# A change to a kernel

A Trainium2 kernel in Tile. Each change is traced through the code before it is run; then its result is given, and at the end why.

## The inputs

From the reference program:

~~~python
kernel_name = 'mk_seq_preln_d1_jaxref_r4_29c9e0'
_drawn_inputs = setup_inputs
def setup_inputs(seed: int=0):
    np.random.seed(seed)
    _w = jnp.asarray
    def _L0_attn_setup():
        import jax, jax.numpy as jnp
        import numpy as np
        NUM_HEADS = 16
        def _l2_normalize_complex(z):
            n = jnp.sqrt(jnp.sum(jnp.abs(z) ** 2, axis=-1, keepdims=True))
            return z / n
        key = jax.random.key(seed)
        k1, k2, k3, k4 = jax.random.split(key, 4)
        B, S, D = (4, 1024, 512)
        scale = 1.0 / np.sqrt(D)
        return {'x': jax.random.normal(k1, (B, S, D), dtype=jnp.float32), 'W_q': jax.random.normal(k2, (D, D), dtype=jnp.float32) * scale, 'W_kv': jax.random.normal(k3, (D, D), dtype=jnp.float32) * scale, 'W_o': jax.random.normal(k4, (D, D), dtype=jnp.float32) * scale}
    _L0_attn_in = _L0_attn_setup()
    def _L0_ffn_setup():
        import jax, jax.numpy as jnp
        import numpy as np
        B, S, H, I = (1, 64, 512, 1536)
        def _quantized_matmul(x, w, scale):
            wq = w.astype(jnp.float8_e4m3fn).astype(x.dtype)
            y = jnp.einsum('bsi,io->bso', x, wq)
            return y * scale
        key = jax.random.key(seed)
        ks = jax.random.split(key, 7)
        return {'x': jax.random.normal(ks[0], (B, S, H), dtype=jnp.float32), 'gate_w': jax.random.normal(ks[1], (H, I), dtype=jnp.float32) * 0.02, 'up_w': jax.random.normal(ks[2], (H, I), dtype=jnp.float32) * 0.02, 'down_w': jax.random.normal(ks[3], (I, H), dtype=jnp.float32) * 0.02, 'gate_scale': jax.random.uniform(ks[4], (I,), dtype=jnp.float32, minval=0.5, maxval=1.5), 'up_scale': jax.random.uniform(ks[5], (I,), dtype=jnp.float32, minval=0.5, maxval=1.5), 'down_scale': jax.random.uniform(ks[6], (H,), dtype=jnp.float32, minval=0.5, maxval=1.5)}
    _L0_ffn_in = _L0_ffn_setup()
    _d = {'L0_attn_x': _L0_attn_in['x'], 'L0_attn_W_q': _L0_attn_in['W_q'], 'L0_attn_W_kv': _L0_attn_in['W_kv'], 'L0_attn_W_o': _L0_attn_in['W_o'], 'L0_ffn_gate_w': _L0_ffn_in['gate_w'], 'L0_ffn_up_w': _L0_ffn_in['up_w'], 'L0_ffn_down_w': _L0_ffn_in['down_w'], 'L0_ffn_gate_scale': _L0_ffn_in['gate_scale'], 'L0_ffn_up_scale': _L0_ffn_in['up_scale'], 'L0_ffn_down_scale': _L0_ffn_in['down_scale']}
    _x0 = _d['L0_attn_x']
    _d['L0_attn_x'] = jax.random.normal(jax.random.fold_in(jax.random.key(seed), 1), (4, 512, 512), dtype=_x0.dtype)
    del _x0
    return _d
def setup_inputs(seed=0):
    import zlib
    import numpy as np
    out = dict(_drawn_inputs(seed))
    spreads = {}
    factors = {}
    for name, (base, spread) in spreads.items():
        noise = np.random.default_rng([zlib.crc32(name.encode()), seed]).standard_normal(out[name].shape)
        drawn = base * np.exp(spread * noise) if base else spread * noise
        out[name] = jnp.asarray(drawn.astype(out[name].dtype))
    for name, factor in factors.items():
        out[name] = (out[name] * factor).astype(out[name].dtype)
    return out
~~~

## The kernel

This version passes the check below.

~~~python
from contextlib import ExitStack
import concourse.bass as bass
import concourse.tile as tile
from concourse import mybir
from concourse._compat import with_exitstack
F32 = mybir.dt.float32
I32 = mybir.dt.int32
F32R = mybir.dt.float32r
AF = mybir.ActivationFunctionType
ALU = mybir.AluOpType
AX = mybir.AxisListType
PSUM = bass.MemoryType.PSUM
P = 128
HD = 32
HK = HD // 2
EPS = 1e-5
E4M3_MIN_NORMAL = 2.0**-6
E4M3_OVERFLOW = 464.0
ROUNDER = 1.5 * 2.0**20
DOWN = 2.0**-40
HUGE = 3.0e38
@with_exitstack
def tile_fft_attention_then_fp8_ffn(
    ctx: ExitStack,
    tc: tile.TileContext,
    x: bass.AP,
    w_q: bass.AP,
    w_kv: bass.AP,
    w_oT: bass.AP,
    gate_w: bass.AP,
    up_w: bass.AP,
    down_w: bass.AP,
    gate_scale: bass.AP,
    up_scale: bass.AP,
    down_scale: bass.AP,
    tables: bass.AP,
    out: bass.AP,
):
    nc = tc.nc
    B, S, D = x.shape
    FF = gate_w.shape[1]
    H = D // HD
    KC = D // P
    MC = FF // P
    TC = S // P
    NB = FF // S
    const = ctx.enter_context(tc.tile_pool(name="const", bufs=1))
    big = ctx.enter_context(tc.tile_pool(name="big", bufs=7))
    work = ctx.enter_context(tc.tile_pool(name="work", bufs=2))
    ps = ctx.enter_context(tc.tile_pool(name="ps", bufs=2, space=PSUM))
    dram = ctx.enter_context(tc.tile_pool(name="dram", bufs=1, space=bass.MemoryType.DRAM))
    chunks = [(b, c) for b in range(B) for c in range(TC)]
    N = len(chunks)
    tab = const.tile([P, 5, P], F32, name="tab")
    nc.sync.dma_start(tab, tables)
    fwd, inv, tri, ones, ident = (tab[:, i, :] for i in range(5))
    xt = {}
    def load_x(i):
        b, c = chunks[i]
        t = work.tile([P, D], F32, tag="x", name=f"x_{b}_{c}", bufs=4)
        nc.sync.dma_start(t, x[b, c * P : (c + 1) * P, :])
        xt[i] = t
    def big_tile(name, dtype=F32):
        return big.tile([P, KC, D], dtype, tag="big", name=name)
    load_x(0)
    raw = []
    for i, w in enumerate((w_q, w_kv, w_oT)):
        t = big_tile(f"raw{i}")
        (nc.scalar if i == 1 else nc.sync).dma_start(t, w.rearrange("(k p) n -> p k n", p=P))
        raw.append(t)
        if i == 1:
            load_x(1)
    gus = const.tile([P, 2, MC], F32, name="gus")
    dsc = const.tile([P, D], F32, name="dsc")
    nc.scalar.dma_start(gus[:, 0, :], gate_scale)
    nc.scalar.dma_start(gus[:, 1, :], up_scale)
    nc.scalar.dma_start(dsc, down_scale.partition_broadcast(P))
    nhalf = const.tile([P, 2 * H], F32, name="nhalf")
    nc.gpsimd.memset(nhalf, -0.5)
    tri_r = const.tile([P, P], F32R, name="tri_r")
    ones_r = const.tile([P, P], F32R, name="ones_r")
    nc.vector.tensor_copy(tri_r, tri)
    nc.vector.tensor_copy(ones_r, ones)
    wg = const.tile([P, KC, FF], F32R, name="wg")
    wu = const.tile([P, KC, FF], F32R, name="wu")
    wd = const.tile([P, MC, D], F32R, name="wd")
    y_all = dram.tile([B, TC, P, D], F32, name="y_all")
    wq = big_tile("wq")
    wkv = big_tile("wkv")
    wo = big_tile("wo")
    for w, r in ((wq, raw[0]), (wkv, raw[1])):
        for i in range(KC):
            pw = ps.tile([P, D], F32, tag="acc", name="pw", bufs=4)
            for j in range(KC):
                nc.tensor.matmul(
                    pw[:, j * P : (j + 1) * P],
                    lhsT=r[:, j, i * P : (i + 1) * P],
                    rhs=fwd,
                    start=True,
                    stop=True,
                )
            nc.scalar.copy(w[:, i, :], pw)
    def fold_wo():
        for j in range(KC):
            pw = ps.tile([P, D], F32, tag="acc", name="pw", bufs=4)
            nc.tensor.matmul(pw, lhsT=inv, rhs=raw[2][:, j, :], start=True, stop=True)
            nc.scalar.copy(wo[:, j, :], pw)
    QN = 1024
    def load_block(w, n):
        t = big_tile("rawf")
        if w is down_w:
            src = w[n * KC * P : (n + 1) * KC * P, :]
        else:
            src = w[:, n * D : (n + 1) * D]
        nc.sync.dma_start(t, src.rearrange("(k p) n -> p k n", p=P))
        return t
    def quantize(dst, w):
        h = QN // D
        a, m = (work.tile([P, h, D], F32, tag="qt", name=f"qt{i}", bufs=3) for i in range(2))
        nc.scalar.activation(a, w, AF.Abs, scale=DOWN)
        nc.vector.tensor_scalar(
            m.bitcast(I32), a.bitcast(I32), 0x7F800000, None, ALU.bitwise_and
        )
        nc.gpsimd.tensor_scalar(a, a, -E4M3_OVERFLOW * DOWN, HUGE, ALU.add, ALU.mult)
        nc.vector.scalar_tensor_tensor(m, a, E4M3_MIN_NORMAL * DOWN, m, ALU.max, ALU.max)
        nc.vector.scalar_tensor_tensor(a, m, ROUNDER / DOWN, w, ALU.mult, ALU.add)
        nc.vector.scalar_tensor_tensor(dst, m, -ROUNDER / DOWN, a, ALU.mult, ALU.add)
    def quantizing():
        h = QN // D
        for n in range(NB):
            for dst, src in ((wg, gate_w), (wu, up_w), (wd, down_w)):
                t = load_block(src, n)
                for k in range(0, KC, h):
                    if src is down_w:
                        to = dst[:, n * KC + k : n * KC + k + h, :]
                    else:
                        to = dst[:, k : k + h, n * D : (n + 1) * D]
                    quantize(to, t[:, k : k + h, :])
                    yield
    def norm_transpose(src, name):
        st = work.tile([P, 6], F32, tag="st6", name=f"st_{name}")
        nc.vector.bn_stats(st, src)
        mv = work.tile([P, 2], F32, tag="mv", name=f"mv_{name}")
        nc.vector.bn_aggr(mv, st)
        rstd = work.tile([P, 1], F32, tag="rstd", name=f"rstd_{name}")
        nc.gpsimd.tensor_scalar(rstd, mv[:, 1:2], EPS, None, ALU.add)
        nc.gpsimd.tensor_tensor(rstd, rstd, nhalf[:, 0:1], ALU.pow)
        xn = work.tile([P, D], F32, tag="xn", name=f"xn_{name}")
        nc.vector.tensor_scalar(xn, src, mv[:, 0:1], rstd, ALU.subtract, ALU.mult)
        return transpose(xn, name)
    def transpose(src, name):
        pt = ps.tile([P, KC, P], F32, tag="tp", name=f"pt_{name}")
        for k in range(KC):
            nc.tensor.transpose(pt[:, k, :], src[:, k * P : (k + 1) * P], ident)
        return pt
    def heads(t):
        return t.rearrange("p (h f) -> p h f", f=HD)
    def halves(v, hi, lo):
        nc.scalar.copy(hi, v)
        nc.vector.tensor_tensor(lo, v, hi.bitcast(F32), ALU.subtract)
    qns, kns, qvs = {}, {}, {}
    def spectra(i):
        b, c = chunks[i]
        nm = f"{b}_{c}"
        if i + 2 < N:
            load_x(i + 2)
        xnT = work.tile([P, KC, P], F32, tag="T", name=f"xnT_{nm}", bufs=3)
        nc.scalar.copy(xnT, norm_transpose(xt[i], f"a{nm}"))
        spec = []
        ss = work.tile([P, 2, H], F32, tag="ss", name=f"ss_{nm}")
        for j, w in enumerate((wq, wkv)):
            pq = ps.tile([P, D], F32, tag="acc", name=f"pq{j}_{nm}", bufs=4)
            for k in range(KC):
                nc.tensor.matmul(
                    pq, lhsT=xnT[:, k, :], rhs=w[:, k, :], start=k == 0, stop=k == KC - 1
                )
            sq = work.tile([P, D], F32, tag="tmp", name=f"sq{j}_{nm}")
            nc.scalar.activation(sq, pq, AF.Square)
            nc.vector.tensor_reduce(ss[:, j, :], heads(sq), AX.X, ALU.add)
            spec.append(pq)
        rn = work.tile([P, 2, H], F32, tag="rn", name=f"rn_{nm}")
        nc.gpsimd.tensor_tensor(
            rn.rearrange("p a h -> p (a h)"),
            ss.rearrange("p a h -> p (a h)"),
            nhalf,
            ALU.pow,
        )
        qn = work.tile([P, D], F32, tag="qn", name=f"qn_{nm}")
        kn = work.tile([P, D], F32, tag="kn", name=f"kn_{nm}")
        for j, t in ((1, kn), (0, qn)):
            nc.vector.tensor_tensor(
                heads(t),
                heads(spec[j]),
                rn[:, j, :].unsqueeze(2).to_broadcast([P, H, HD]),
                ALU.mult,
            )
        kh = work.tile([P, D], F32R, tag="kh", name=f"kh_{nm}")
        kl = work.tile([P, D], F32R, tag="kl", name=f"kl_{nm}")
        halves(kn, kh, kl)
        qns[i] = qn
        kns[i] = (kn, kh, kl)
    before = {}
    def products(i):
        b, c = chunks[i]
        nm = f"{b}_{c}"
        cum = ps.tile([P, D], F32, tag="b", name=f"cum_{nm}")
        parts = [(tri_r, v) for v in kns[i][1:]]
        if c > 0:
            parts = [(ones_r, v) for v in before[i][1:]] + parts
        for n, (w, v) in enumerate(parts):
            nc.tensor.matmul(cum, lhsT=w, rhs=v, start=n == 0, stop=n == len(parts) - 1)
        if c == 0:
            before[i + 1] = kns[i]
        elif c + 1 < TC:
            s = work.tile([P, D], F32, tag="ksum", name=f"ksum_{nm}")
            nc.gpsimd.tensor_tensor(s, before[i][0], kns[i][0], ALU.add)
            sh = work.tile([P, D], F32R, tag="sh", name=f"sh_{nm}")
            sl = work.tile([P, D], F32R, tag="sl", name=f"sl_{nm}")
            halves(s, sh, sl)
            before[i + 1] = (s, sh, sl)
        qn = qns.pop(i)
        qv = work.tile([P, D], F32, tag="qv", name=f"qv_{nm}")
        cross = work.tile([P, D], F32, tag="tmp", name=f"cross_{nm}")
        qh, ch, vh, xh = heads(qn), heads(cum), heads(qv), heads(cross)
        nc.vector.tensor_tensor(qv, qn, cum, ALU.mult)
        nc.vector.tensor_tensor(xh[:, :, :HK], qh[:, :, :HK], ch[:, :, HK:], ALU.mult)
        nc.vector.tensor_tensor(xh[:, :, HK:], qh[:, :, HK:], ch[:, :, :HK], ALU.mult)
        nc.gpsimd.tensor_tensor(
            vh[:, :, 1:HK], vh[:, :, 1:HK], vh[:, :, HK + 1 :], ALU.subtract
        )
        nc.gpsimd.tensor_tensor(
            vh[:, :, HK + 1 :], xh[:, :, 1:HK], xh[:, :, HK + 1 :], ALU.add
        )
        qvs[i] = qv
    def project(i):
        b, c = chunks[i]
        nm = f"{b}_{c}"
        qvT = work.tile([P, KC, P], F32, tag="T", name=f"qvT_{nm}", bufs=3)
        nc.scalar.copy(qvT, transpose(qvs.pop(i), f"v{nm}"))
        po = ps.tile([P, D], F32, tag="b", name=f"po_{nm}")
        for k in range(KC):
            nc.tensor.matmul(
                po, lhsT=qvT[:, k, :], rhs=wo[:, k, :], start=k == 0, stop=k == KC - 1
            )
        y = work.tile([P, D], F32, tag="y", name=f"y_{nm}")
        nc.vector.tensor_tensor(y, po, xt.pop(i), ALU.add)
        nc.sync.dma_start(y_all[b, c], y)
    ys, yhs, yls = {}, {}, {}
    def load_y(b):
        ys[b] = big_tile(f"ys_{b}")
        nc.sync.dma_start(ys[b], y_all[b].rearrange("c p d -> p c d"))
    def norm_y(b, c):
        if c == 0:
            yhs[b] = big_tile(f"yh_{b}", F32R)
            yls[b] = big_tile(f"yl_{b}", F32R)
        pt = norm_transpose(ys[b][:, c, :], f"f{b}_{c}")
        s = slice(c * P, (c + 1) * P)
        halves(pt, yhs[b][:, :, s], yls[b][:, :, s])
    def ffn(b, between):
        yh, yl = yhs.pop(b), yls.pop(b)
        y = ys.pop(b)
        fused = {}
        pd = []
        for m in range(MC + 1):
            if m < MC:
                pgu = []
                for j, w in enumerate((wg, wu)):
                    p = ps.tile([P, S], F32, tag="b", name=f"gu{j}_{b}_{m}")
                    for k in range(KC):
                        for v in (yh, yl):
                            nc.tensor.matmul(
                                p,
                                lhsT=w[:, k, m * P : (m + 1) * P],
                                rhs=v[:, k, :],
                                start=k == 0 and v is yh,
                                stop=k == KC - 1 and v is yl,
                            )
                    pgu.append(p)
                g = work.tile([P, S], F32, tag="tmp", name=f"g_{b}_{m}")
                nc.scalar.activation(g, pgu[0], AF.Silu, scale=gus[:, 0, m : m + 1])
                f = work.tile([P, S], F32, tag="qn", name=f"f_{b}_{m}")
                nc.vector.scalar_tensor_tensor(
                    f, pgu[1], gus[:, 1, m : m + 1], g, ALU.mult, ALU.mult
                )
                fh = work.tile([P, S], F32R, tag="kh", name=f"fh_{b}_{m}")
                fl = work.tile([P, S], F32R, tag="kl", name=f"fl_{b}_{m}")
                halves(f, fh, fl)
                fused[m] = (fh, fl)
            if m > 0:
                for c in range(TC):
                    if m == 1:
                        pd.append(ps.tile([P, D], F32, tag="acc", name=f"pd_{b}_{c}", bufs=4))
                    for v in fused[m - 1]:
                        nc.tensor.matmul(
                            pd[c],
                            lhsT=v[:, c * P : (c + 1) * P],
                            rhs=wd[:, m - 1, :],
                            start=m == 1 and v is fused[m - 1][0],
                            stop=m == MC and v is fused[m - 1][1],
                        )
            between(m)
        for c in range(TC):
            o = work.tile([P, D], F32, tag="qv", name=f"o_{b}_{c}")
            nc.vector.tensor_tensor(o, pd[c], dsc, ALU.mult)
            nc.gpsimd.tensor_tensor(o, o, y[:, c, :], ALU.add)
            nc.sync.dma_start(out[b, c * P : (c + 1) * P, :], o)
    quants = quantizing()
    for i in range(N + 2):
        if i < N:
            spectra(i)
        if i == 0:
            fold_wo()
        if i >= 2:
            project(i - 2)
        if 1 <= i <= N:
            products(i - 1)
        next(quants, None)
        if i == N - 3:
            load_y(0)
        if i >= N - 2:
            norm_y(0, i - N + 2)
    for _ in quants:
        pass
    for b in range(B):
        def between(m, b=b):
            if b + 1 < B:
                if m == 2:
                    load_y(b + 1)
                if m >= MC - TC:
                    if m - MC + TC < TC:
                        norm_y(b + 1, m - MC + TC)
        ffn(b, between)
def _tables():
    import numpy as np
    n = np.arange(HD)[:, None]
    k = np.arange(1, HK)[None, :]
    a = 2.0 * np.pi * ((n * k) % HD) / HD
    one, alt = np.ones((HD, 1)), 1.0 - 2.0 * (n % 2)
    rt = 1.0 / np.sqrt(HD)
    fwd = np.concatenate([one * rt, np.cos(a) / 4, alt * rt, np.sin(a) / 4], axis=1)
    inv = np.concatenate([one, np.cos(a), alt, np.sin(a)], axis=1) / HD
    t = np.zeros((P, 5, P), np.float32)
    t[:, 0] = np.kron(np.eye(P // HD), fwd)
    t[:, 1] = np.kron(np.eye(P // HD), inv)
    t[:, 2] = np.triu(np.ones((P, P)))
    t[:, 3] = 1.0
    t[:, 4] = np.eye(P)
    return t
def kernel(**inputs):
    import numpy as np
    import concourse.bacc as bacc
    from concourse.bass_utils import run_bass_kernel_spmd
    def chunked(v):
        return np.ascontiguousarray(np.asarray(v).reshape(-1, P).T)
    given = {k: np.asarray(v) for k, v in inputs.items()}
    sent = {
        "x": given["L0_attn_x"],
        "w_q": given["L0_attn_W_q"],
        "w_kv": given["L0_attn_W_kv"],
        "w_oT": given["L0_attn_W_o"].T,
        "gate_w": given["L0_ffn_gate_w"],
        "up_w": given["L0_ffn_up_w"],
        "down_w": given["L0_ffn_down_w"],
        "gate_scale": chunked(given["L0_ffn_gate_scale"]),
        "up_scale": chunked(given["L0_ffn_up_scale"]),
        "down_scale": given["L0_ffn_down_scale"],
        "tables": _tables(),
    }
    nc = bacc.Bacc("TRN2", target_bir_lowering=False, num_devices=1)
    arrays, args = {}, []
    for name, a in sent.items():
        a = np.ascontiguousarray(a)
        arrays[f"in_{name}"] = a
        args.append(
            nc.dram_tensor(f"in_{name}", a.shape, mybir.dt.from_np(a.dtype), kind="ExternalInput").ap()
        )
    args.append(nc.dram_tensor("out_0", given["L0_attn_x"].shape, F32, kind="ExternalOutput").ap())
    with tile.TileContext(nc) as tc:
        tile_fft_attention_then_fp8_ffn(tc, *args)
    r = run_bass_kernel_spmd(nc, [arrays], core_ids=[0])
    return r.results[0]["out_0"]
~~~

## The check

Each version is built for the chip and then run in the instruction-level simulator with its race detector on. The run must end, and the outputs must be finite and agree with the reference within bounds. A version can fail by a data race, a semaphore race, a deadlock, NaN or inf, wrong values, a read of memory that it has not written, or a refusal by the build. The simulator fills memory that was never written with NaN and refuses most reads of bytes that still belong to an earlier tile. Tile gives a tile its slot at its first write; tiles of one tag take their slots in the order in which the code first writes them, while other ready work may be reordered; a deadlock over slots is found when the kernel is built.

## Change 1, to the kernel above

~~~diff
--- before.py
+++ after.py
@@ -44,8 +44,9 @@
     MC = FF // P
     TC = S // P
     NB = FF // S
+    ctx.enter_context(tc.manual_schedule())
     const = ctx.enter_context(tc.tile_pool(name="const", bufs=1))
-    big = ctx.enter_context(tc.tile_pool(name="big", bufs=7))
+    big = ctx.enter_context(tc.tile_pool(name="big", bufs=6))
     work = ctx.enter_context(tc.tile_pool(name="work", bufs=2))
     ps = ctx.enter_context(tc.tile_pool(name="ps", bufs=2, space=PSUM))
     dram = ctx.enter_context(tc.tile_pool(name="dram", bufs=1, space=bass.MemoryType.DRAM))
@@ -57,7 +58,7 @@
     xt = {}
     def load_x(i):
         b, c = chunks[i]
-        t = work.tile([P, D], F32, tag="x", name=f"x_{b}_{c}", bufs=4)
+        t = work.tile([P, D], F32, tag="x", name=f"x_{b}_{c}", bufs=6)
         nc.sync.dma_start(t, x[b, c * P : (c + 1) * P, :])
         xt[i] = t
     def big_tile(name, dtype=F32):
@@ -66,10 +67,10 @@
     raw = []
     for i, w in enumerate((w_q, w_kv, w_oT)):
         t = big_tile(f"raw{i}")
-        (nc.scalar if i == 1 else nc.sync).dma_start(t, w.rearrange("(k p) n -> p k n", p=P))
+        nc.sync.dma_start(t, w.rearrange("(k p) n -> p k n", p=P))
         raw.append(t)
-        if i == 1:
-            load_x(1)
+        if i < 2:
+            load_x(i + 1)
     gus = const.tile([P, 2, MC], F32, name="gus")
     dsc = const.tile([P, D], F32, name="dsc")
     nc.scalar.dma_start(gus[:, 0, :], gate_scale)
@@ -88,7 +89,7 @@
     wq = big_tile("wq")
     wkv = big_tile("wkv")
     wo = big_tile("wo")
-    for w, r in ((wq, raw[0]), (wkv, raw[1])):
+    def fold_in(w, r):
         for i in range(KC):
             pw = ps.tile([P, D], F32, tag="acc", name="pw", bufs=4)
             for j in range(KC):
@@ -100,54 +101,77 @@
                     stop=True,
                 )
             nc.scalar.copy(w[:, i, :], pw)
-    def fold_wo():
+    def fold_out(w, r):
         for j in range(KC):
             pw = ps.tile([P, D], F32, tag="acc", name="pw", bufs=4)
-            nc.tensor.matmul(pw, lhsT=inv, rhs=raw[2][:, j, :], start=True, stop=True)
-            nc.scalar.copy(wo[:, j, :], pw)
+            nc.tensor.matmul(pw, lhsT=inv, rhs=r[:, j, :], start=True, stop=True)
+            nc.scalar.copy(w[:, j, :], pw)
     QN = 1024
-    def load_block(w, n):
-        t = big_tile("rawf")
-        if w is down_w:
-            src = w[n * KC * P : (n + 1) * KC * P, :]
-        else:
-            src = w[:, n * D : (n + 1) * D]
-        nc.sync.dma_start(t, src.rearrange("(k p) n -> p k n", p=P))
-        return t
-    def quantize(dst, w):
-        h = QN // D
-        a, m = (work.tile([P, h, D], F32, tag="qt", name=f"qt{i}", bufs=3) for i in range(2))
+    QH = QN // D
+    units = []
+    for n in range(NB):
+        for dst, src in ((wg, gate_w), (wu, up_w), (wd, down_w)):
+            for k in range(0, KC, QH):
+                if src is down_w:
+                    to = dst[:, n * KC + k : n * KC + k + QH, :]
+                else:
+                    to = dst[:, k : k + QH, n * D : (n + 1) * D]
+                units.append((to, src, n, k))
+    staged = {}
+    quant = {}
+    def load_unit(u):
+        _, src, n, k = units[u]
+        if k == 0:
+            t = big_tile("rawf")
+            if src is down_w:
+                rows = src[n * KC * P : (n + 1) * KC * P, :]
+            else:
+                rows = src[:, n * D : (n + 1) * D]
+            nc.sync.dma_start(t, rows.rearrange("(k p) n -> p k n", p=P))
+            staged[u] = staged[u + 1] = t
+    def quant_abs(u):
+        if u >= len(units):
+            return
+        k = units[u][3]
+        w = staged[u][:, k : k + QH, :]
+        a = work.tile([P, QH, D], F32, tag="qa", name=f"qa_{u}")
         nc.scalar.activation(a, w, AF.Abs, scale=DOWN)
+        quant[u] = (w, a)
+    def quant_step(u):
+        if u not in quant:
+            return
+        w, a = quant[u]
+        m = work.tile([P, QH, D], F32, tag="qm", name=f"qm_{u}", bufs=1)
         nc.vector.tensor_scalar(
             m.bitcast(I32), a.bitcast(I32), 0x7F800000, None, ALU.bitwise_and
         )
         nc.gpsimd.tensor_scalar(a, a, -E4M3_OVERFLOW * DOWN, HUGE, ALU.add, ALU.mult)
-        nc.vector.scalar_tensor_tensor(m, a, E4M3_MIN_NORMAL * DOWN, m, ALU.max, ALU.max)
-        nc.vector.scalar_tensor_tensor(a, m, ROUNDER / DOWN, w, ALU.mult, ALU.add)
-        nc.vector.scalar_tensor_tensor(dst, m, -ROUNDER / DOWN, a, ALU.mult, ALU.add)
-    def quantizing():
-        h = QN // D
-        for n in range(NB):
-            for dst, src in ((wg, gate_w), (wu, up_w), (wd, down_w)):
-                t = load_block(src, n)
-                for k in range(0, KC, h):
-                    if src is down_w:
-                        to = dst[:, n * KC + k : n * KC + k + h, :]
-                    else:
-                        to = dst[:, k : k + h, n * D : (n + 1) * D]
-                    quantize(to, t[:, k : k + h, :])
-                    yield
-    def norm_transpose(src, name):
+        quant[u] = (w, a, m)
+    def quant_floor(u):
+        if u in quant:
+            _, a, m = quant[u]
+            nc.vector.scalar_tensor_tensor(m, a, E4M3_MIN_NORMAL * DOWN, m, ALU.max, ALU.max)
+    def quant_round(u):
+        if u in quant:
+            w, a, m = quant.pop(u)
+            nc.vector.scalar_tensor_tensor(a, m, ROUNDER / DOWN, w, ALU.mult, ALU.add)
+            nc.vector.scalar_tensor_tensor(
+                units[u][0], m, -ROUNDER / DOWN, a, ALU.mult, ALU.add
+            )
+    def stats(src, name):
         st = work.tile([P, 6], F32, tag="st6", name=f"st_{name}")
         nc.vector.bn_stats(st, src)
-        mv = work.tile([P, 2], F32, tag="mv", name=f"mv_{name}")
+        mv = work.tile([P, 2], F32, tag="mv", name=f"mv_{name}", bufs=3)
         nc.vector.bn_aggr(mv, st)
-        rstd = work.tile([P, 1], F32, tag="rstd", name=f"rstd_{name}")
+        rstd = work.tile([P, 1], F32, tag="rstd", name=f"rstd_{name}", bufs=3)
         nc.gpsimd.tensor_scalar(rstd, mv[:, 1:2], EPS, None, ALU.add)
         nc.gpsimd.tensor_tensor(rstd, rstd, nhalf[:, 0:1], ALU.pow)
+        return mv, rstd
+    def normed(src, mv_rstd, name):
+        mv, rstd = mv_rstd
         xn = work.tile([P, D], F32, tag="xn", name=f"xn_{name}")
         nc.vector.tensor_scalar(xn, src, mv[:, 0:1], rstd, ALU.subtract, ALU.mult)
-        return transpose(xn, name)
+        return xn
     def transpose(src, name):
         pt = ps.tile([P, KC, P], F32, tag="tp", name=f"pt_{name}")
         for k in range(KC):
@@ -155,72 +179,89 @@
         return pt
     def heads(t):
         return t.rearrange("p (h f) -> p h f", f=HD)
-    def halves(v, hi, lo):
-        nc.scalar.copy(hi, v)
-        nc.vector.tensor_tensor(lo, v, hi.bitcast(F32), ALU.subtract)
-    qns, kns, qvs = {}, {}, {}
-    def spectra(i):
-        b, c = chunks[i]
-        nm = f"{b}_{c}"
-        if i + 2 < N:
-            load_x(i + 2)
-        xnT = work.tile([P, KC, P], F32, tag="T", name=f"xnT_{nm}", bufs=3)
-        nc.scalar.copy(xnT, norm_transpose(xt[i], f"a{nm}"))
-        spec = []
-        ss = work.tile([P, 2, H], F32, tag="ss", name=f"ss_{nm}")
-        for j, w in enumerate((wq, wkv)):
-            pq = ps.tile([P, D], F32, tag="acc", name=f"pq{j}_{nm}", bufs=4)
-            for k in range(KC):
-                nc.tensor.matmul(
-                    pq, lhsT=xnT[:, k, :], rhs=w[:, k, :], start=k == 0, stop=k == KC - 1
-                )
-            sq = work.tile([P, D], F32, tag="tmp", name=f"sq{j}_{nm}")
-            nc.scalar.activation(sq, pq, AF.Square)
-            nc.vector.tensor_reduce(ss[:, j, :], heads(sq), AX.X, ALU.add)
-            spec.append(pq)
-        rn = work.tile([P, 2, H], F32, tag="rn", name=f"rn_{nm}")
+    st_x, xns, xnTs, pqs, sss, rns, qns, kns, sums, cums, qvs, qvTs, pos = (
+        {} for _ in range(13)
+    )
+    def nm(i):
+        return "%d_%d" % chunks[i]
+    def x_stats(i):
+        st_x[i] = stats(xt[i], f"a{nm(i)}")
+    def x_norm(i):
+        xns[i] = normed(xt[i], st_x.pop(i), f"a{nm(i)}")
+    def x_transpose(i):
+        pt = transpose(xns.pop(i), f"a{nm(i)}")
+        xnTs[i] = work.tile([P, KC, P], F32, tag="T", name=f"xnT_{nm(i)}", bufs=3)
+        nc.scalar.copy(xnTs[i], pt)
+    def spectrum(i, j):
+        if j == 0:
+            pqs[i] = []
+            sss[i] = work.tile([P, 2, H], F32, tag="ss", name=f"ss_{nm(i)}")
+        pq = ps.tile([P, D], F32, tag="acc", name=f"pq{j}_{nm(i)}", bufs=4)
+        w = (wq, wkv)[j]
+        for k in range(KC):
+            nc.tensor.matmul(
+                pq, lhsT=xnTs[i][:, k, :], rhs=w[:, k, :], start=k == 0, stop=k == KC - 1
+            )
+        pqs[i].append(pq)
+    def squares(i, j):
+        sq = work.tile([P, D], F32, tag="tmp", name=f"sq{j}_{nm(i)}", bufs=3)
+        nc.scalar.activation(sq, pqs[i][j], AF.Square)
+        nc.vector.tensor_reduce(sss[i][:, j, :], heads(sq), AX.X, ALU.add)
+    def norms(i):
+        rns[i] = work.tile([P, 2, H], F32, tag="rn", name=f"rn_{nm(i)}")
         nc.gpsimd.tensor_tensor(
-            rn.rearrange("p a h -> p (a h)"),
-            ss.rearrange("p a h -> p (a h)"),
+            rns[i].rearrange("p a h -> p (a h)"),
+            sss.pop(i).rearrange("p a h -> p (a h)"),
             nhalf,
             ALU.pow,
         )
-        qn = work.tile([P, D], F32, tag="qn", name=f"qn_{nm}")
-        kn = work.tile([P, D], F32, tag="kn", name=f"kn_{nm}")
-        for j, t in ((1, kn), (0, qn)):
-            nc.vector.tensor_tensor(
-                heads(t),
-                heads(spec[j]),
-                rn[:, j, :].unsqueeze(2).to_broadcast([P, H, HD]),
-                ALU.mult,
-            )
-        kh = work.tile([P, D], F32R, tag="kh", name=f"kh_{nm}")
-        kl = work.tile([P, D], F32R, tag="kl", name=f"kl_{nm}")
-        halves(kn, kh, kl)
-        qns[i] = qn
+    def scaled(i, j, t):
+        nc.vector.tensor_tensor(
+            heads(t),
+            heads(pqs[i][j]),
+            rns[i][:, j, :].unsqueeze(2).to_broadcast([P, H, HD]),
+            ALU.mult,
+        )
+    def k_scaled(i):
+        kn = work.tile([P, D], F32, tag="kn", name=f"kn_{nm(i)}", bufs=3)
+        scaled(i, 1, kn)
+        kh = work.tile([P, D], F32R, tag="kh", name=f"kh_{nm(i)}", bufs=3)
+        kl = work.tile([P, D], F32R, tag="kl", name=f"kl_{nm(i)}", bufs=3)
+        nc.scalar.copy(kh, kn)
         kns[i] = (kn, kh, kl)
-    before = {}
-    def products(i):
-        b, c = chunks[i]
-        nm = f"{b}_{c}"
-        cum = ps.tile([P, D], F32, tag="b", name=f"cum_{nm}")
+    def k_low(i):
+        kn, kh, kl = kns[i]
+        nc.vector.tensor_tensor(kl, kn, kh.bitcast(F32), ALU.subtract)
+    def q_scaled(i):
+        qns[i] = work.tile([P, D], F32, tag="qn", name=f"qn_{nm(i)}")
+        scaled(i, 0, qns[i])
+    def k_sum(i):
+        c = chunks[i][1]
+        if c == 0:
+            sums[i + 1] = kns[i]
+        elif c + 1 < TC:
+            s = work.tile([P, D], F32, tag="ksum", name=f"ksum_{nm(i)}")
+            nc.gpsimd.tensor_tensor(s, sums[i][0], kns[i][0], ALU.add)
+            sh = work.tile([P, D], F32R, tag="sh", name=f"sh_{nm(i)}")
+            sl = work.tile([P, D], F32R, tag="sl", name=f"sl_{nm(i)}")
+            nc.scalar.copy(sh, s)
+            sums[i + 1] = (s, sh, sl)
+    def k_sum_low(i):
+        if 0 < chunks[i][1] < TC - 1:
+            s, sh, sl = sums[i + 1]
+            nc.vector.tensor_tensor(sl, s, sh.bitcast(F32), ALU.subtract)
+    def running(i):
+        cum = ps.tile([P, D], F32, tag="b", name=f"cum_{nm(i)}")
         parts = [(tri_r, v) for v in kns[i][1:]]
-        if c > 0:
-            parts = [(ones_r, v) for v in before[i][1:]] + parts
+        if chunks[i][1] > 0:
+            parts = [(ones_r, v) for v in sums[i][1:]] + parts
         for n, (w, v) in enumerate(parts):
             nc.tensor.matmul(cum, lhsT=w, rhs=v, start=n == 0, stop=n == len(parts) - 1)
-        if c == 0:
-            before[i + 1] = kns[i]
-        elif c + 1 < TC:
-            s = work.tile([P, D], F32, tag="ksum", name=f"ksum_{nm}")
-            nc.gpsimd.tensor_tensor(s, before[i][0], kns[i][0], ALU.add)
-            sh = work.tile([P, D], F32R, tag="sh", name=f"sh_{nm}")
-            sl = work.tile([P, D], F32R, tag="sl", name=f"sl_{nm}")
-            halves(s, sh, sl)
-            before[i + 1] = (s, sh, sl)
-        qn = qns.pop(i)
-        qv = work.tile([P, D], F32, tag="qv", name=f"qv_{nm}")
-        cross = work.tile([P, D], F32, tag="tmp", name=f"cross_{nm}")
+        cums[i] = cum
+    def products(i):
+        qn, cum = qns.pop(i), cums.pop(i)
+        qv = work.tile([P, D], F32, tag="qv", name=f"qv_{nm(i)}")
+        cross = work.tile([P, D], F32, tag="tmp", name=f"cross_{nm(i)}", bufs=3)
         qh, ch, vh, xh = heads(qn), heads(cum), heads(qv), heads(cross)
         nc.vector.tensor_tensor(qv, qn, cum, ALU.mult)
         nc.vector.tensor_tensor(xh[:, :, :HK], qh[:, :, :HK], ch[:, :, HK:], ALU.mult)
@@ -232,30 +273,40 @@
             vh[:, :, HK + 1 :], xh[:, :, 1:HK], xh[:, :, HK + 1 :], ALU.add
         )
         qvs[i] = qv
+    def v_transpose(i):
+        pt = transpose(qvs.pop(i), f"v{nm(i)}")
+        qvTs[i] = work.tile([P, KC, P], F32, tag="T", name=f"qvT_{nm(i)}", bufs=3)
+        nc.scalar.copy(qvTs[i], pt)
     def project(i):
-        b, c = chunks[i]
-        nm = f"{b}_{c}"
-        qvT = work.tile([P, KC, P], F32, tag="T", name=f"qvT_{nm}", bufs=3)
-        nc.scalar.copy(qvT, transpose(qvs.pop(i), f"v{nm}"))
-        po = ps.tile([P, D], F32, tag="b", name=f"po_{nm}")
+        po = ps.tile([P, D], F32, tag="b", name=f"po_{nm(i)}")
+        qvT = qvTs.pop(i)
         for k in range(KC):
             nc.tensor.matmul(
                 po, lhsT=qvT[:, k, :], rhs=wo[:, k, :], start=k == 0, stop=k == KC - 1
             )
-        y = work.tile([P, D], F32, tag="y", name=f"y_{nm}")
-        nc.vector.tensor_tensor(y, po, xt.pop(i), ALU.add)
+        pos[i] = po
+    def finish(i):
+        b, c = chunks[i]
+        y = xt.pop(i)
+        nc.vector.tensor_tensor(y, pos.pop(i), y, ALU.add)
         nc.sync.dma_start(y_all[b, c], y)
-    ys, yhs, yls = {}, {}, {}
+    ys, yhs, yls, st_y = {}, {}, {}, {}
     def load_y(b):
         ys[b] = big_tile(f"ys_{b}")
         nc.sync.dma_start(ys[b], y_all[b].rearrange("c p d -> p c d"))
-    def norm_y(b, c):
+    def y_stats(b, c):
+        st_y[b, c] = stats(ys[b][:, c, :], f"f{b}_{c}")
+    def y_norm(b, c):
         if c == 0:
             yhs[b] = big_tile(f"yh_{b}", F32R)
             yls[b] = big_tile(f"yl_{b}", F32R)
-        pt = norm_transpose(ys[b][:, c, :], f"f{b}_{c}")
+        xns["y", b, c] = normed(ys[b][:, c, :], st_y.pop((b, c)), f"f{b}_{c}")
+    def y_transpose(b, c):
+        pt = transpose(xns.pop(("y", b, c)), f"f{b}_{c}")
         s = slice(c * P, (c + 1) * P)
-        halves(pt, yhs[b][:, :, s], yls[b][:, :, s])
+        hi, lo = yhs[b][:, :, s], yls[b][:, :, s]
+        nc.scalar.copy(hi, pt)
+        nc.vector.tensor_tensor(lo, pt, hi.bitcast(F32), ALU.subtract)
     def ffn(b, between):
         yh, yl = yhs.pop(b), yls.pop(b)
         y = ys.pop(b)
@@ -276,15 +327,17 @@
                                 stop=k == KC - 1 and v is yl,
                             )
                     pgu.append(p)
-                g = work.tile([P, S], F32, tag="tmp", name=f"g_{b}_{m}")
+                g = work.tile([P, S], F32, tag="tmp", name=f"g_{b}_{m}", bufs=3)
                 nc.scalar.activation(g, pgu[0], AF.Silu, scale=gus[:, 0, m : m + 1])
                 f = work.tile([P, S], F32, tag="qn", name=f"f_{b}_{m}")
                 nc.vector.scalar_tensor_tensor(
                     f, pgu[1], gus[:, 1, m : m + 1], g, ALU.mult, ALU.mult
                 )
-                fh = work.tile([P, S], F32R, tag="kh", name=f"fh_{b}_{m}")
-                fl = work.tile([P, S], F32R, tag="kl", name=f"fl_{b}_{m}")
-                halves(f, fh, fl)
+                fh = work.tile([P, S], F32R, tag="kh", name=f"fh_{b}_{m}", bufs=3)
+                fl = work.tile([P, S], F32R, tag="kl", name=f"fl_{b}_{m}", bufs=3)
+                nc.scalar.copy(fh, f)
+                between(m, 0)
+                nc.vector.tensor_tensor(fl, f, fh.bitcast(F32), ALU.subtract)
                 fused[m] = (fh, fl)
             if m > 0:
                 for c in range(TC):
@@ -298,37 +351,89 @@
                             start=m == 1 and v is fused[m - 1][0],
                             stop=m == MC and v is fused[m - 1][1],
                         )
-            between(m)
+            between(m, 1)
         for c in range(TC):
             o = work.tile([P, D], F32, tag="qv", name=f"o_{b}_{c}")
             nc.vector.tensor_tensor(o, pd[c], dsc, ALU.mult)
             nc.gpsimd.tensor_tensor(o, o, y[:, c, :], ALU.add)
             nc.sync.dma_start(out[b, c * P : (c + 1) * P, :], o)
-    quants = quantizing()
-    for i in range(N + 2):
-        if i < N:
-            spectra(i)
+    U1 = 12
+    def at(f, i, *more):
+        if 0 <= i < N:
+            f(i, *more)
+    for i in range(2):
+        x_stats(i)
+        x_norm(i)
+    x_transpose(0)
+    fold_in(wq, raw[0])
+    fold_in(wkv, raw[1])
+    for i in range(N + 3):
+        u = i - 1
+        at(spectrum, i, 0)
         if i == 0:
-            fold_wo()
-        if i >= 2:
-            project(i - 2)
-        if 1 <= i <= N:
-            products(i - 1)
-        next(quants, None)
+            fold_out(wo, raw[2])
+        if i < U1:
+            load_unit(i)
+        at(x_stats, i + 2)
         if i == N - 3:
             load_y(0)
-        if i >= N - 2:
-            norm_y(0, i - N + 2)
-    for _ in quants:
-        pass
+        yc = i - (N - 2)
+        if 0 <= yc < TC:
+            y_stats(0, yc)
+        at(finish, i - 3)
+        at(load_x, i + 3)
+        at(k_scaled, i - 1)
+        at(k_sum, i - 1)
+        at(q_scaled, i - 1)
+        at(k_low, i - 1)
+        if u < U1:
+            quant_step(u)
+        at(squares, i, 0)
+        at(spectrum, i, 1)
+        at(k_sum_low, i - 1)
+        if u < U1:
+            quant_floor(u)
+        at(squares, i, 1)
+        at(norms, i)
+        at(v_transpose, i - 2)
+        at(x_norm, i + 2)
+        if 0 <= yc < TC:
+            y_norm(0, yc)
+        at(running, i - 1)
+        at(products, i - 1)
+        at(project, i - 2)
+        at(x_transpose, i + 1)
+        if 0 <= yc < TC:
+            y_transpose(0, yc)
+        if u < U1:
+            quant_round(u)
+        if u + 1 < U1:
+            quant_abs(u + 1)
     for b in range(B):
-        def between(m, b=b):
+        def between(m, part, b=b):
+            if b == 0:
+                u = U1 + m
+                if part == 0 and u < len(units):
+                    if m == 0:
+                        load_unit(u)
+                        quant_abs(u)
+                    quant_step(u)
+                    quant_floor(u)
+                elif part == 1 and u < len(units):
+                    if u + 1 < len(units):
+                        load_unit(u + 1)
+                        quant_abs(u + 1)
+                    quant_round(u)
             if b + 1 < B:
-                if m == 2:
+                c = m - (MC - TC)
+                if m == MC - TC - 2 and part == 0:
                     load_y(b + 1)
-                if m >= MC - TC:
-                    if m - MC + TC < TC:
-                        norm_y(b + 1, m - MC + TC)
+                if 0 <= c < TC:
+                    if part == 0:
+                        y_stats(b + 1, c)
+                    else:
+                        y_norm(b + 1, c)
+                        y_transpose(b + 1, c)
         ffn(b, between)
 def _tables():
     import numpy as np
~~~

### Trace

1. The diff, in order:
 - `manual_schedule()` is entered. Tag `big` goes 7 to 6 slots and `x` 4 to 6. The raw loads all go on sync, and x_2 is loaded early.
 - The folds become functions. Quantizing is split into load/abs/step/floor/round, with tags `qa` (2) and `qm` (1) replacing `qt` (3).
 - The norm splits into `stats`/`normed`, with `mv` and `rstd` at 3. Attention splits into about fifteen stages, with `tmp`, `kn`, `kh`, `kl` at 3.
 - Tag `y` goes, and `finish` writes into the x tile.
 - `ffn` calls `between` twice per m. The main loop runs N+3 trips.

2. Sizes: B=4, TC=4, N=16, KC=4, MC=12, NB=3. `units` has 3·3·2 = 18 entries, and `U1 = 12`. What `manual_schedule` does inside is not printed. The steps below test issue exactly in code order, the strictest reading for slots.

3. SBUF bytes per partition.
 - const: 2560+96+2048+128+512+512+3·24576 = 79584.
 - big: 6·8192 = 49152.
 - work: x 12288, qa 8192, qm 4096, xn 4096, T 6144, tmp 6144, qn 4096, kn/kh/kl 18432, ksum/sh/sl 12288, qv 4096, which is 79872. Small ones: ss 256, rn 256, st6 64, mv 96, rstd 96, which is 768.
 - Total 209376. The Trainium skill's SBUF page gives about 208 KiB usable on trn2, leaving about 3,500. The old version adds to 79584+57344+72384 = 209312, so growth is 64 bytes. Space holds.
 - PSUM: acc 4, tp 2, b 2 = 8 banks, unchanged.

4. Does `big` with 6 slots deadlock? First writes: raw0, raw1, raw2, wq, wkv, then wo by `fold_out` at i=0, six in all. `load_unit(0)` follows `fold_out`; raw0 was last read in `fold_in(wq, raw[0])`, before the loop. i=2 takes raw1's slot and i=4 raw2's. i=6 needs rawf0, whose unit 1 is rounded at i=2. i=8 and i=10 are alike. This needs any freed slot rather than a fixed rotation; the language has a free pool. Unit 11 is rounded at i=12, then ys_0 comes at i=13 and yh_0, yl_0 at i=14: wq, wkv, wo plus three, exactly six.

5. `big` in the FFN. wq and wkv are last read at i=15, wo by `project(15)` at i=17. Units 12, 14 and 16 take those three. Unit 17 is rounded at m=5 part 1; `load_y(1)` is at m = 12-4-2 = 6, and yh_1, yl_1 at m=8. Six are live. ys_2 comes at m=6 of ffn(1), after ffn(0)'s output loop read ys_0. Closed.

6. Quantizing. At i=0, u=-1: `if u not in quant: return` covers it, and `quant_abs(0)` follows `load_unit(0)`. At i=1, step/floor/round of 0, then abs of 1 from `staged[u + 1]`. At i=12 unit 11 finishes and no abs(12) is issued. In ffn(0), m=0 part 0 loads and abs's 12. Part 1 abs's 13 before rounding 12, so two `qa` are live in 2 slots. `qm` is written only after the previous round, so one suffices. m=5 handles 17 and asks for no 18.

7. Are quantized weights read before written? Columns 1024 on are units 12 to 15, done at m=3, first read at m=8. wd rows 8 to 11 are units 16 and 17, done at m=5, first read at m=9. Units 0 to 11 precede the FFN.

8. `x`: x_0, x_1, x_2 are preloaded. At trip i, `finish(i-3)` precedes `load_x(i+3)`, so x_{i-2}..x_{i+3} are six tiles in six slots. `x_stats(i+2)` reads a tile loaded a trip earlier. `finish` writes `y` in place; its other readers, stats and norm of that chunk, were issued long before, and the store follows the write by tracked dependency. The final trip i=18 runs `finish(15)`.

9. PSUM `acc`: at trip i, pq0_i is written while pq0_{i-1}, pq1_{i-1} await `k_scaled`/`q_scaled`. That is three; pq1_i comes after those reads. At i=0 the fold's pw tiles rotate beside pq0_0, each copied out at once. `pd` takes four at m=1, after all of it. Tag `b`: po_{i-3} is read by `finish` before `running(i-1)` writes cum; then po_{i-2} takes the other slot and lives to the next trip. po_15 ends at i=18, before gu tiles.

10. Do the key sums arrive under the right index? For c=0, `sums[i + 1] = kns[i]`. At c=1 `k_sum` reads it and sets the next; c=2 likewise; c=3 sets none. `running` with c>0 reads `sums[i]`, always set a trip before. kl is written by `k_low` and sl by `k_sum_low`, both ahead of `running`. kh of c=0 is read until one trip later, needing 2 of 3 slots. sh of c=1 is read by `running` at c=2 while sh of c=2 exists: 2 of 2, with no third until the next batch.

11. Other tags. xn: x_norm(0) and (1) fill two; x_transpose(0) frees one before x_norm(2). At i=14, xn_15 and y's (0,0) coexist, two. T: one xnT and one qvT live, within 3. qv: `v_transpose(i-2)` is before `products(i-1)`. rn_{i-1} is read before `norms(i)` writes. ss is filled by both `squares` calls before the pow. mv/rstd hold at most two pairs.

12. y path. `load_y(0)` at i=13 reads chunks stored by i=6. y_stats/norm/transpose cover yc 0..3 at i=14..17. Later batches use m=8..11: part 0 stats, part 1 norm and transpose, before the next `ffn` pops yh, yl. `y_all` is a pool tile, so store-to-load is tracked. The skill's DMA page warns that one queue does not order such a pair; the dependency supplies the wait.

13. `between(m, 0)` sits between the fh copy and the fl write. It touches no `kl`, `kh` or `qn` tile. fl is written before the m+1 pass reads `fused[m]`.

14. gpsimd still sees only SBUF: mv, ss, kn sums, qv and a among them. Vector ops take at most one PSUM input, as the skill's PSUM page requires: `pos.pop(i)` with x, pqs with rn, qn with cum. F32R tiles are still written as F32R. Thirteen dictionaries match thirteen names, and bufs agree wherever a tag recurs.

15. No fault was found. The riskiest access is the rawf load at i=6 with only six `big` slots; `quant_round(u)` at i=2 closes it, if freed slots are reusable out of rotation. In-order issue yields no cycle in any tag. Residual doubt lies in the unprinted behaviour of `manual_schedule` and the margin of about 3,500 bytes. The forecast is a pass.

Verdict before the run: it passes the check (chance of passing: 88 in 100).

### Result

The version passed the check. It also gave the right result on a Trainium2 chip.

## Why change 1 passed

A near version deadlocked:

~~~text
DeadlockException: Deadlock detected!
Tile x_1_2_383 (needed by I-384, InstDMACopy from kernel.py::62) is waiting for a slot of tag 'x' of pool 'work' (bufs=6); all of that tag's slots are held by x_0_0_73, x_0_1_77, x_0_2_81, x_0_3_194, x_1_0_235, x_1_1_298.
If the tiles on a line above must be live at the same time, raise bufs= for their tag or give some of them another tag.
  line 483, in kernel: with tile.TileContext(nc) as tc:
~~~

From that version to this one:

~~~diff
--- before.py
+++ after.py
@@ -373,5 +373,4 @@
         if i == 0:
             fold_out(wo, raw[2])
-        at(load_x, i + 3)
         if i < U1:
             load_unit(i)
@@ -383,4 +382,5 @@
             y_stats(0, yc)
         at(finish, i - 3)
+        at(load_x, i + 3)
         at(k_scaled, i - 1)
         at(k_sum, i - 1)
~~~

The place that the near version gets wrong is tag `x`, with `bufs=6`. At trip i, `at(finish, i - 3)` reads and stores the oldest x tile, and only then does `at(load_x, i + 3)` ask for a slot. The live tiles are then chunks i-2 to i+3, exactly six.

The near version has `at(load_x, i + 3)` before `at(finish, i - 3)`. Its first conflict is at i=3: chunk 6, `x_1_2`, is loaded while chunks 0 to 5 are held. The message names exactly these: `x_0_0`, `x_0_1`, `x_0_2`, `x_0_3`, `x_1_0`, `x_1_1`. Slot 0 is freed only by `finish(0)` and its store, which the code writes later in the same trip. Likely `manual_schedule()` keeps code order, so that release cannot move ahead of the load. The message states the slot rule (all slots of the tag are held); the code gives the order. The build found the near version's deadlock, so no program of it reached a chip. The printed version passed the check and was right on the chip.

Another tight tag, `big`, also closes: units 10 and 11 are rounded by i=12, `ys_0` comes at i=13 and `yh_0`, `yl_0` at i=14, beside `wq`, `wkv` and `wo`.

The trace in hindsight. Step 8 decided it: `finish(i-3)` precedes `load_x(i+3)`, giving six tiles in six slots, the order whose reversal deadlocks. Step 1 is false in "calls `between` twice per m": for m=12 the part-0 call is skipped, being inside `if m < MC:`, so that pass makes one call. This does no harm. The totals 209376 and 209312 recount correctly. Step 15 names the `rawf` load at i=6 as riskiest, though `rawf0` was released at i=2, four trips earlier; tag `x` has no trip to spare. Step 2 tested code order as the strictest reading, because the body of `manual_schedule` is not printed; the result does not show what that body does. The result settles the doubts on the space margin and on slot reuse in `big`.

To carry over. When a Tile kernel is put in a hand-ordered schedule, count for each tag the tiles live at each first write, and check that the last access of a tile of that tag is written before the write that needs its slot, as `finish(i-3)` is before `load_x(i+3)` here.
